# A change to a kernel

A Trainium2 kernel in raw Bass. Each change is traced through the code before it is run; then its result is given, and at the end why.

## The inputs

From the reference program:

~~~python
kernel_name = 'mk_flamingo_gated_d1_seqx_r4_92a3e9'
~~~

The reference program's inputs, by name, type and shape:

~~~text
x: float32 [16, 128, 1024]
ctx_4096: float32 [16, 128, 1024]
g_xattn: float32 [1]
g_ffn: float32 [1]
L0_xattn_Wq: float32 [128, 128]
L0_xattn_bq: float32 [128]
L0_xattn_Wk: float32 [128, 128]
L0_xattn_bk: float32 [128]
L0_xattn_Wv: float32 [128, 128]
L0_xattn_bv: float32 [128]
L0_xattn_Wo: float32 [128, 128]
L0_xattn_bo: float32 [128]
L0_ffn_gate_w: int32 [1024, 3584]
L0_ffn_gate_z: int32 [8, 3584]
L0_ffn_gate_s: float32 [8, 3584]
L0_ffn_up_w: int32 [1024, 3584]
L0_ffn_up_z: int32 [8, 3584]
L0_ffn_up_s: float32 [8, 3584]
L0_ffn_down_w: int32 [3584, 1024]
L0_ffn_down_z: int32 [28, 1024]
L0_ffn_down_s: float32 [28, 1024]
~~~

## The kernel

This version passes the check below. Parts that the changes do not touch are left out, as marked.

~~~python
import concourse.bass as bass
from concourse import mybir
from contextlib import ExitStack
def flamingo_layer(nc, x_in, ctx_in, g_xattn, g_ffn, WqT, bq, WkT, bk, WvT, bv, WoT, bo,
                   gate_w, gate_z, gate_s, up_w, up_z, up_s, down_w, down_z, down_s, out):
    fp32, fp16, bf16, i32 = mybir.dt.float32, mybir.dt.float16, mybir.dt.bfloat16, mybir.dt.int32
    ALU, ACT, AX = mybir.AluOpType, mybir.ActivationFunctionType, mybir.AxisListType
    P = 128
    B, C, T = x_in.shape
    HEADS, WIN = 8, 16
    HD = C // HEADS
    PAD = WIN // 2
    QB = 32
    KW = QB + WIN
    NJ = T // QB
    HG = 4
    GC = HG * HD
    S = 4
    JQ = NJ // S
# ... lines 20 to 33 stand in the diff
    NC = F // (P * SC)
    ROWS = B * C
    TB = 1024
    NT = ROWS // TB
    TT = TB // P
# ... lines 39 to 43 left out
    NCT = T // P
# ... lines 45 to 47 left out
    KH = NK // 2
# ... lines 49 to 52 left out
    with ctx:
        def sb(name, shape, dt, stack=ctx):
            return stack.enter_context(nc.sbuf_tensor(name, shape, dt))
        def sem(name):
            return ctx.enter_context(nc.semaphore(name))
# ... lines 58 to 62 left out
        scale = sb("scale", [P, 2, SC, 3, NK], fp32)
        def as_rows(b, n=1):
# ... lines 65 to 80 stand in the diff
        pr = sb("pr", [P, 2, 2, JQ, KW], fp32, att)
        rmax = sb("rmax", [P, 2, 2, JQ], fp32, att)
        wq = sb("wq", [P, C], fp32, att)
        wk = sb("wk", [P, C], fp32, att)
        wv = sb("wv", [P, C], fp32, att)
# ... lines 86 to 92 stand in the diff
        xr = sb("xr", [P, T], fp32, att)
        xn = sb("xn", [P, T], fp32, att)
        oT = xn
        on = as_rows(B - 1).rearrange("p (n c) -> p n c", c=C)
# ... lines 97 to 99 left out
        stats = sb("stats", [P, 2, 2, 6], fp32, att)
        mv = sb("mv", [P, 2, 2], fp32, att)
        var_eps = sb("var_eps", [P, 2], fp32, att)
# ... lines 103 to 116 stand in the diff
        w_int = sb("w_int", [P, 2, SC, 2, NK, P], fp16)
        d_int = sb("d_int", [P, 2, SC, T], fp16)
# ... lines 119 to 123 left out
        row_dram = nc.dram_tensor("rows_after_attention", (B, P, T), fp32, kind="Internal").ap()
        pair = [ctx.enter_context(nc.psum_tensor(f"bank{n}", [P, 2, HALF], fp32)) for n in range(4)]
        bank = [pair[n // 2][:, n % 2, :] for n in range(8)]
# ... lines 127 to 133 stand in the diff
        zeroed, consts_made, masks_made, gates_ready = (
# ... lines 135 to 141 stand in the diff
        stats_done, mv_done, shift_done, x_normed = (
            sem("stats_done"), sem("mv_done"), sem("shift_done"), sem("x_normed"))
        stats2_done, mv2_done, shift2_done, row_normed = (
            sem("stats2_done"), sem("mv2_done"), sem("shift2_done"), sem("row_normed"))
        residual_set = sem("residual_set")
        projected, high_taken, emptied_proj = sem("projected"), sem("high_taken"), sem("emptied_proj")
# ... lines 148 to 154 stand in the diff
        unit_ready, acc_started, summed, silu_ready, hid_ready, h_hi_ready, h_lo_ready = (
            sem("unit_ready"), sem("acc_started"), sem("summed"), sem("silu_ready"), sem("hid_ready"),
            sem("h_hi_ready"), sem("h_lo_ready"))
        down_ready, d_summed, d_scaled, d_added = (
            sem("down_ready"), sem("d_summed"), sem("d_scaled"), sem("d_added"))
        row_back = [sem(f"rows_of_block{t}_back") for t in range(NT)]
# ... lines 161 to 172 stand in the diff
        tasks = first_tasks + [t for b in range(B) for s in range(S) for part in tasks_of(b, s) for t in part]
        tasks += end_tasks
# ... lines 175 to 185 stand in the diff
        for u, kind, b in ((LAST_X, "x", B - 2), (LAST_O, "o", B - 1), (LAST_TURN, "x", B - 1)):
            last_at[u] = [(kind, b, 0), (kind, b, 1)]
        last_pair = {t: u % 4 for u, some in last_at.items() for t in some}
# ... lines 189 to 243 left out
        def _(sp):
# ... lines 245 to 249 left out
                    sp.wait_ge(x_normed, b - 1)
                sp.dma_start(rows[b % 4][:, :], x_in[b]).then_inc(x_loaded[b % 2], 16)
# ... lines 252 to 261 stand in the diff
                    sp.wait_ge(scores_ready, S * (b - 1))
                for h in range(HG):
                    for hg in range(2):
# ... lines 265 to 281 stand in the diff
                    for d in (0, KW):
# ... lines 283 to 289 stand in the diff
            load_x(1)
            for n, v in enumerate((bq, bk, bo)):
                sp.dma_start(bias[:, n:n + 1], v.rearrange("(p a) -> p a", a=1)).then_inc(bias_loaded, 16)
            for m, v in enumerate((gate_s, up_s)):
                sp.dma_start(gu_stage[m * NK:(m + 1) * NK, 0:F], v).then_inc(s_loaded, 16)
# ... lines 295 to 301 stand in the diff
                slot = n % 2
                if not first:
                    sp.wait_ge(w_cast, c * NPC + n - 1)
                if n < NGU:
                    ww, zz = ((gate_w, gate_z), (up_w, up_z))[n % 2]
                    col, k = (c * SC + n // 4) * P, n // 2 % 2 * KH
                    src = ww[k * P:(k + KH) * P, bass.ds(col, P)].rearrange("(k p) i -> p k i", p=P)
                    zrc = zz[k:k + KH, bass.ds(col, P)].partition_broadcast(P)
                else:
                    r, col = c * SC + (n - NGU) // 2, n % 2 * KH * P
                    src = down_w[bass.ds(r * P, P), col:col + KH * P].rearrange("p (k i) -> p k i", k=KH)
                    zrc = down_z[bass.ds(r, 1), col:col + KH * P].rearrange("a (k i) -> (a k) i", k=KH)\
                        .partition_broadcast(P)
                sp.dma_start(raw_w[:, slot], src).then_inc(raw_loaded[slot], 16)
                sp.dma_start(raw_z[:, slot], zrc).then_inc(raw_loaded[slot], 16)
# ... lines 317 to 325 stand in the diff
            for b in range(B):
                if b == B - 1:
# ... lines 328 to 359 left out
        def _(pool):
            nc.gpsimd.memset(minus_half[:, :], -0.5).then_inc(consts_made, 1)
# ... lines 362 to 369 stand in the diff
                pool.wait_ge(moments_ready, b + 1)
                if b:
# ... lines 372 to 387 left out
            def split_p(b, s):
# ... lines 389 to 392 left out
                src = pr[:, buf].rearrange("p g x k -> p (g x) k")
                hi, lo = halves_of_p(buf)
# ... lines 395 to 400 stand in the diff
                nc.gpsimd.tensor_tensor(raw_z[:, slot], raw_w[:, slot], raw_z[:, slot], ALU.subtract)\
                    .then_inc(zero_taken, 1)
# ... lines 403 to 433 stand in the diff
                        set_residual(b)
                    if b == B - 1 and s < N_ZERO:
                        take_zero(0, s)
# ... lines 437 to 443 stand in the diff
                nc.gpsimd.tensor_tensor(h_lo[:, q % 2, :], acc[:, q % 2, 0, :], h_hi[:, q % 2, :], ALU.subtract)\
                    .then_inc(h_lo_ready, 1)
            def add_down(c, x):
# ... lines 447 to 452 left out
                part = d_part[:, (count(0, x, False) - 1) % 2, :]
                into = oacc[:, x % NCT, x // NCT // SC % NT, :]
                nc.gpsimd.tensor_tensor(into, into, part, ALU.add).then_inc(d_added, 1)
            for n in range(N_ZERO, NGU):
                take_zero(0, n)
            def zero_sums(tile):
                if tile == 0:
                    pool.wait_ge(unit_ready, 1)
                if tile == 1:
# ... lines 462 to 468 stand in the diff
                    for at in due(c, u, 0, last):
                        take_zero(*at)
                    if first and u in ZERO_SUMS_AT:
# ... lines 472 to 483 left out
                    add_down(NC - 1, x)
# ... lines 485 to 500 stand in the diff
                        act.wait_ge(k_moved, 128 * b)
                    nc.scalar.activation(k_hl[:, 0, n * HALF:(n + 1) * HALF], src, ACT.Identity, bias=bias[:, 1:2])\
                        .then_inc(high_taken, 1)
                elif kind == "q":
                    nc.scalar.activation(q_hl[b % 2][:, 0, n * HALF:(n + 1) * HALF], src, ACT.Identity, bias=bias[:, 0:1])\
                        .then_inc(high_taken, 1)
                elif kind == "x":
                    nc.scalar.activation(xT[:, b, 0, 4 * n:4 * n + 4, :].rearrange("p k r -> p (k r)"), src,
                                         ACT.Copy, scale=XS).then_inc(high_taken, 1)
# ... lines 510 to 512 left out
            def take_pT(n):
                act.wait_ge(probs_turned, n + 1)
                for hg in range(2):
                    last = nc.scalar.activation(pT[0:2 * KW, n % 2, hg, :], turned[hg][0:2 * KW, :], ACT.Copy)
                last.then_inc(pT_ready, 1)
            def norm_x(b):
                act.wait_ge(shift_done, b + 1)
                if b:
                    act.wait_ge(projected, done("o", b - 3, 1) if b >= 3 else done("q", b - 1, 1))
                nc.scalar.activation(xn[:, :], rows[b % 4][:, :], ACT.Identity, bias=shift[:, 0:1], scale=rstd[:, 0:1])\
                    .then_inc(x_normed, 1)
# ... lines 524 to 544 left out
            for dst, src, loaded in ((wk, WkT, wk_loaded), (wq, WqT, wq_loaded), (wv, WvT, wv_loaded), (wo, WoT, wo_loaded)):
                act.dma_start(dst[:, :], src).then_inc(loaded, 16)
            act.dma_start(bv_col[:, :], bv.rearrange("(p a) -> p a", a=1)).then_inc(wo_loaded, 16)
            act.dma_start(bv_all, bv.partition_broadcast(P)).then_inc(bv_loaded, 16)
# ... lines 549 to 552 left out
            norm_x(0)
            act.wait_ge(bias_loaded, 48)
# ... lines 555 to 561 stand in the diff
            act.wait_ge(gates_ready, 1)
            act.wait_ge(bias_turned, 1)
            nc.scalar.activation(bo_sum[:, :], mixed[:, 0:1], ACT.Identity, bias=bias[:, 2:3]).then_inc(bias_summed, 1)
            act.wait_ge(bias_summed, 1)
            nc.scalar.activation(bo_g[:, :], bo_sum[:, :], ACT.Copy, scale=tanh_g[:, 0:1]).then_inc(bias_ready, 1)
            act.wait_ge(s_turned, 1)
            nc.scalar.activation(scales[:, :, 0:2, :].rearrange("p n m k -> p n (m k)"),
                                 bank[5][:, 0:F // P * 2 * NK].rearrange("p (n mk) -> p n mk", mk=2 * NK),
                                 ACT.Copy).then_inc(s_kept, 1)
            nc.scalar.activation(scales[:, :, 2, :].rearrange("p n t -> p t n"),
                                 bank[4][:, 0:NCT * (F // P)].rearrange("p (t n) -> p t n", t=NCT),
                                 ACT.Copy).then_inc(s_kept, 1)
# ... lines 574 to 596 stand in the diff
                    act.wait_ge(d_summed, count(c - 1, -1, True))
                nc.scalar.activation(scale[:, par], scales[:, bass.ds(c * SC, SC)], ACT.Copy).then_inc(scale_ready, 1)
# ... lines 599 to 661 left out
        def _(dve):
# ... lines 663 to 668 left out
            def moments_x(b):
                dve.wait_ge(x_loaded[b % 2], 16 * (b // 2 + 1))
                if b:
# ... lines 672 to 678 stand in the diff
            def soften(b, s):
# ... lines 680 to 703 stand in the diff
                    dve.wait_ge(projected, done(kind, b, n))
                    if n == 0:
                        dve.wait_ge(residual_set, b + 1)
                    row = rows[b % 4][:, n * HALF:(n + 1) * HALF]
                    nc.vector.scalar_tensor_tensor(out=row, in0=src, scalar=tanh_g[:, 0:1], in1=row,
# ... lines 709 to 722 stand in the diff
                    nc.vector.scalar_tensor_tensor(out=lo, in0=src, scalar=bias[:, 1:2], in1=hi,
                                                   op0=ALU.add, op1=ALU.subtract).then_inc(emptied_proj, 1)
                elif kind == "q":
                    hi, lo = (q_hl[b % 2][:, part, n * HALF:(n + 1) * HALF] for part in range(2))
                    nc.vector.scalar_tensor_tensor(out=lo, in0=src, scalar=bias[:, 0:1], in1=hi,
                                                   op0=ALU.add, op1=ALU.subtract).then_inc(emptied_proj, 1)
                elif kind == "x":
                    hi, lo = (xT[:, b, part, 4 * n:4 * n + 4, :].rearrange("p k r -> p (k r)") for part in range(2))
                    nc.vector.scalar_tensor_tensor(out=lo, in0=src, scalar=XS, in1=hi,
                                                   op0=ALU.mult, op1=ALU.subtract).then_inc(emptied_proj, 1)
# ... lines 733 to 735 left out
            moments_x(1)
# ... lines 737 to 764 stand in the diff
                dve.wait_ge(unit_ready, (c * NQT + q) * QG + 2 * k + m + 1)
# ... lines 766 to 819 left out
        def _(pe):
# ... lines 821 to 840 stand in the diff
                    last = nc.tensor.matmul(to[:, :], wq[:, :], xn[:, half], start=True, stop=True)
                elif kind == "t":
                    pe.wait_ge(normalized, S * b + 2 * n + 2)
# ... lines 844 to 850 stand in the diff
                    for k in range(4):
                        f = (4 * n + k) * P
                        last = nc.tensor.transpose(to[:, k * P:(k + 1) * P], xr[:, f:f + P], ident[:, :])
                last.then_inc(projected, 1)
# ... lines 855 to 866 stand in the diff
                        for of_k in range(2):
                            for jj, hg in tiles:
                                r, c = slice(GC * hg, GC * hg + GC), slice(QB * jj, QB * jj + QB)
                                t = QB * (JQ * s + JJ * jg + jj)
                                dst = score[hg][c, jg * HG * KW:(jg + 1) * HG * KW].rearrange("p (h k) -> p h k", k=KW)
                                last = nc.tensor.matmul(dst, q_hl[b % 2][r, of_q, t:t + QB], km[b % 2][r, of_k, :, t:t + KW],
                                                        start=False, stop=(jg + of_q + of_k == 3), skip_group_check=True)
                last.then_inc(scores_ready, 1)
            def turn_probs(n):
                pe.wait_ge(p_lo, n + 1)
                if n:
                    pe.wait_ge(pT_ready, n)
                for hg in range(2):
                    for x in range(JQ):
# ... lines 881 to 910 stand in the diff
            pe.wait_ge(wq_loaded, 16)
            for t in first_tasks[2:4]:
# ... lines 913 to 917 left out
            nc.tensor.matmul(mixed[:, 0:1], wo[:, :], bv_col[:, :], start=True, stop=True).then_inc(bias_turned, 1)
            pe.wait_ge(s_loaded, 48)
            for n in range(F // P):
                last = nc.tensor.transpose(bank[5][:, n * 2 * NK:(n + 1) * 2 * NK], gu_stage[0:2 * NK, n * P:(n + 1) * P],
                                           ident[0:2 * NK, 0:2 * NK])
            for n in range(NCT):
                last = nc.tensor.transpose(bank[4][:, n * (F // P):(n + 1) * (F // P)],
                                           d_stage[0:F // P, n * P:(n + 1) * P], ident[0:F // P, 0:F // P])
            last.then_inc(s_turned, 1)
            for b in range(B):
                for s in range(S):
# ... lines 929 to 950 stand in the diff
                        last = nc.tensor.matmul(dst[:, h, :], weights, rows_of(h, part),
                                                start=(part == 0), stop=(part == 1))
                return last
            def gate_up(c, u, par):
# ... lines 955 to 957 left out
                half = TT // 2
# ... lines 959 to 971 left out
            def turn_out(b, slot):
# ... lines 973 to 977 left out
                for ct_ in range(NCT):
                    last = nc.tensor.transpose(pair[slot][:, ct_ // 4, ct_ % 4 * P:(ct_ % 4 + 1) * P],
                                               oacc[:, ct_, b // TT, r:r + P], ident[:, :])
                last.then_inc(out_turned, 1)
            def one(c, par, first, last):
                for u in range(NU):
                    x = down_unit(c, u)
                    if first and u in last_at:
                        if emptied(c, u):
                            pe.wait_ge(*emptied(c, u))
                        for t in last_at[u]:
# ... lines 989 to 1004 stand in the diff
                    if u % 3 < 2:
# ... lines 1006 to 1020 left out
def kernel(**inputs):
# ... lines 1022 to 1027 left out
    for name in _INS:
# ... lines 1029 to 1031 left out
        args.append(nc.dram_tensor(f"in_{name}_dram", a.shape, _mybir.dt.from_np(a.dtype), kind="ExternalInput").ap())
    args.append(nc.dram_tensor("out_0_dram", (16, 128, 1024), _mybir.dt.float32, kind="ExternalOutput").ap())
# ... lines 1034 to 1036 left out
~~~

## The check

Each version is built for the chip and then run in the instruction-level simulator with its race detector on. The run must end, and the outputs must be finite and agree with the reference within bounds. A version can fail by a data race, a semaphore race, a deadlock, NaN or inf, wrong values, a read of memory that it has not written, or a refusal by the build. The simulator fills memory that was never written with NaN and refuses most reads of bytes that still belong to an earlier tile.

## Change 1, to the kernel above

~~~diff
--- before.py
+++ after.py
@@ -20,14 +20,10 @@
     JJ = P // QB
     JG = JQ // JJ
     HALF = 512
-    V1 = HD + 1
     EPS = 1e-5
     MASKED = -1e30
-    VW = 3
-    NV = -(-NJ // VW)
-    VSTEP = VW * QB
-    CW = T + WIN
-    VLAST = CW - VSTEP * (NV - 1)
+    VW = P // QB
+    NV = T // P
     F = gate_w.shape[1]
     NK = T // P
     SC = 2
@@ -65,16 +61,16 @@
             return xT[:, b:b + n].rearrange("p b h k r -> p (b h k r)").bitcast(fp32)
         gu_stage, d_stage = as_rows(B - 4, 4), as_rows(B - 5)
         att = ExitStack()
-        ct = sb("ct", [P, CW], fp32, att)
+        ct = sb("ct", [P, T], fp32, att)
         k_hl = sb("k_hl", [P, 2, T], fp16, att)
-        vn_hl = sb("vn_hl", [P, NV, 2, HEADS, V1], fp16, att)
+        vn_hl = sb("vn_hl", [P, NV, HEADS, 2, HD], fp16, att)
         rows = [sb("row0", [P, T], fp32, att)]
         q_hl = [sb("q_hl0", [P, 2, T], fp16, att)]
         km = [sb("km0", [P, 2, HG, T + WIN], fp16, att)]
-        vt = [sb("vt0", [P, NJ, 2, HEADS, V1], fp16, att)]
+        vt = [sb("vt0", [P, NJ, HEADS, 2, HD], fp16, att)]
         q_hl.append(sb("q_hl1", [P, 2, T], fp16, att))
         km.append(sb("km1", [P, 2, HG, T + WIN], fp16, att))
-        vt.append(sb("vt1", [P, NJ, 2, HEADS, V1], fp16, att))
+        vt.append(sb("vt1", [P, NJ, HEADS, 2, HD], fp16, att))
         rows.append(sb("row1", [P, T], fp32, att))
         p_hl = sb("p_hl", [P, 2, 2 * JQ * 2 * KW + P - 2 * KW], fp16, att)
         pT = sb("pT", [P, 2, 2, JQ * P], fp16, att)
@@ -86,7 +82,8 @@
         bias = sb("bias", [P, 3], fp32, att)
         bv_col = sb("bv_col", [P, 1], fp32, att)
         ident16 = sb("ident16", [P, P], fp16, att)
-        spread = sb("spread", [P, QB], bf16, att)
+        ones16 = sb("ones16", [P, 1], fp16, att)
+        spread = sb("spread", [P, P], bf16, att)
         window = sb("window", [P, KW], bf16, att)
         rows.append(sb("row2", [P, T], fp32, att))
         rows.append(sb("row3", [P, T], fp32, att))
@@ -103,14 +100,19 @@
         minus_half = sb("minus_half", [P, 1], fp32, att)
         rstd = sb("rstd", [P, 2], fp32, att)
         shift = sb("shift", [P, 2], fp32, att)
-        rinv = sb("rinv", [P, JG * HEADS], fp32, att)
+        rinv = sb("rinv", [P, 2, JG * HEADS], fp32, att)
+        o_sum = sb("o_sum", [P, 2, JG * HEADS, HD], fp32, att)
         bv_all = xr[:, 0:C]
-        v_pad = xr[:, C:C + HEADS * V1].bitcast(fp16).rearrange("p (a h d) -> p a h d", a=2, d=V1)
+        v_pad = xr[:, C:2 * C].bitcast(fp16).rearrange("p (h a d) -> p h a d", a=2, d=HD)
+        V_MOVES = 16 * 2 * (VW + 2)
         def halves_of_p(buf):
             at = p_hl[:, buf, 0:2 * JQ * 2 * KW].rearrange("p (x h k) -> p x h k", h=2, k=KW)
             return at[:, :, 0, :], at[:, :, 1, :]
         def slot_of(j):
             return j % VW * NV + j // VW
+        def sums_at(n):
+            at = JQ * KW + JG * HEADS * (n % 2)
+            return bank[4][:, 0:JG * HEADS] if n == S * B - 1 else score[0][:, at:at + JG * HEADS]
         att.close()
         raw_w = sb("raw_w", [P, 2, KH, P], i32)
         raw_z = sb("raw_z", [P, 2, KH, P], i32)
@@ -127,7 +129,7 @@
         proj, score, mixed = (bank[0], bank[1], bank[7]), bank[2:4], bank[6]
         turned = [half[:, :].bitcast(fp16) for half in bank[4:6]]
         all_scores = pair[1][:, :, 0:JQ * KW].rearrange("p n (j k) -> p n j k", k=KW)
-        all_mixed = mixed[:, 0:JG * HEADS * V1].rearrange("p (x d) -> p x d", d=V1)
+        all_mixed = mixed[:, 0:JG * HEADS * 2 * HD].rearrange("p (x a d) -> p x a d", a=2, d=HD)
         wv_loaded, wk_loaded, wq_loaded, wo_loaded = (
             sem("wv_loaded"), sem("wk_loaded"), sem("wq_loaded"), sem("wo_loaded"))
         bias_loaded, bv_loaded, gates_loaded = sem("bias_loaded"), sem("bv_loaded"), sem("gates_loaded")
@@ -135,7 +137,7 @@
             sem("zeroed"), sem("consts_made"), sem("masks_made"), sem("gates_ready"))
         km_zeroed = [sem("km0_zeroed"), sem("km1_zeroed")]
         bias_turned, bias_summed, bias_ready = sem("bias_turned"), sem("bias_summed"), sem("bias_ready")
-        pad_hi, pad_lo, pad_placed, ones_placed = sem("pad_hi"), sem("pad_lo"), sem("pad_placed"), sem("ones_placed")
+        pad_hi, pad_lo, pad_placed = sem("pad_hi"), sem("pad_lo"), sem("pad_placed")
         x_loaded = [sem("even_x_loaded"), sem("odd_x_loaded")]
         ctx_loaded, k_moved, v_placed, row_kept = sem("ctx_loaded"), sem("k_moved"), sem("v_placed"), sem("row_kept")
         eps_added, root_taken = [sem("eps_added"), sem("eps2_added")], [sem("root_taken"), sem("root2_taken")]
@@ -148,7 +150,8 @@
         scores_ready, max_ready, shifted, probs_ready, p_hi, p_lo = (
             sem("scores_ready"), sem("max_ready"), sem("shifted"), sem("probs_ready"), sem("p_hi"), sem("p_lo"))
         probs_turned, pT_ready, mix_ready = sem("probs_turned"), sem("pT_ready"), sem("mix_ready")
-        sums_inverted, normalized = sem("sums_inverted"), sem("normalized")
+        sums_ready, sums_inverted, mix_taken, normalized, turned_back = (
+            sem("sums_ready"), sem("sums_inverted"), sem("mix_taken"), sem("normalized"), sem("turned_back"))
         s_loaded, s_turned, s_kept = sem("s_loaded"), sem("s_turned"), sem("s_kept")
         raw_loaded = [sem("raw0_loaded"), sem("raw1_loaded")]
         zero_taken, w_cast, scale_ready = sem("zero_taken"), sem("w_cast"), sem("scale_ready")
@@ -161,12 +164,12 @@
         out_turned, out_ready = sem("out_turned"), sem("out_ready")
         stored, oacc_zeroed = sem("stored"), sem("oacc_zeroed")
         def tasks_of(b, s):
-            v, k, q = ([(kind, b + 1, n) for n in range(3 if kind == "v" else 2)] if b + 1 < B else [] for kind in "vkq")
+            v, k, q = ([(kind, b + 1, n) for n in range(2)] if b + 1 < B else [] for kind in "vkq")
             t, o = ([(kind, b - 1, n) for n in range(2)] if b else [] for kind in "to")
             x = [("x", b - 2, 0)] if b >= 2 else []
             x_end = [("x", b - 3, 1)] if b >= 3 else []
-            return ((x_end + k[:1], k[1:]), (q[:1], q[1:] + t[:1]), (v[:2], v[2:] + t[1:]), (x, o))[s]
-        first_tasks = [(kind, 0, n) for kind in "kq" for n in range(2)] + [("v", 0, n) for n in range(3)]
+            return ((x_end, k[:1], k[1:]), (q[:1], q[1:], t[:1]), (v[:1], v[1:], t[1:]), (x, o[:1], o[1:]))[s]
+        first_tasks = [(kind, 0, n) for kind in "kqv" for n in range(2)]
         end_tasks = [("x", B - 3, 1), ("t", B - 1, 0)]
         last_tasks = [("t", B - 1, 1)] + [(kind, b, n) for kind, b in (("x", B - 2), ("o", B - 1), ("x", B - 1))
                                           for n in range(2)]
@@ -175,11 +178,16 @@
         n_ring = len(tasks)
         tasks += last_tasks
         place = {t: n for n, t in enumerate(tasks)}
+        low_place = {t: n for n, t in enumerate([t for t in tasks if t[0] != "t"])}
         high_place = {t: n for n, t in enumerate([t for t in tasks if t[0] not in "ot"])}
         def done(kind, b, n):
             return place[kind, b, n] + 1
         def high_done(kind, b, n):
             return high_place[kind, b, n] + 1
+        def low_done(kind, b, n):
+            return low_place[kind, b, n] + 1
+        def bank_emptied(kind, b, n):
+            return (turned_back, 2 * b + n + 1) if kind == "t" else (emptied_proj, low_done(kind, b, n))
         LAST_MIX, LAST_T, LAST_X, LAST_O, LAST_TURN = 2, 5, 8, 11, 20
         NEXT_NORM, LAST_ADD, LAST_STD, LAST_NORM, LAST_XT = 4, 12, 13, 16, 21
         last_at = {LAST_T: [("t", B - 1, 1)]}
@@ -252,10 +260,10 @@
             def load_ctx(b):
                 if b:
                     sp.wait_ge(projected, done("k", b - 1, 1))
-                    sp.wait_ge(projected, done("v", b - 1, 2))
-                sp.dma_start(ct[:, PAD:PAD + T], ctx_in[b]).then_inc(ctx_loaded, 16)
+                    sp.wait_ge(projected, done("v", b - 1, 1))
+                sp.dma_start(ct[:, :], ctx_in[b]).then_inc(ctx_loaded, 16)
             def move_k(b):
-                sp.wait_ge(emptied_proj, done("k", b, 1))
+                sp.wait_ge(emptied_proj, low_done("k", b, 1))
                 if b < 2:
                     sp.wait_ge(km_zeroed[b % 2], 1)
                 else:
@@ -265,17 +273,20 @@
                         lo = GC * hg + HD * h
                         sp.dma_start(km[b % 2][lo:lo + HD, :, h, PAD:PAD + T], k_hl[lo:lo + HD, :, :]).then_inc(k_moved, 16)
             def place_v(b):
-                sp.wait_ge(emptied_proj, done("v", b, 2))
+                sp.wait_ge(emptied_proj, low_done("v", b, 1))
                 if b >= 2:
                     sp.wait_ge(mix_ready, S * (b - 1))
                 to = vt[b % 2]
                 for d in (0, KW):
-                    sp.dma_start(to[d:d + PAD, 1:NV], vn_hl[0:PAD, 1:NV]).then_inc(v_placed, 16)
-                    sp.dma_start(to[d + PAD:d + KW, 0:NV], vn_hl[PAD:KW, 0:NV]).then_inc(v_placed, 16)
-                    sp.dma_start(to[d:d + KW - PAD, NV:2 * NV], vn_hl[QB:QB + KW - PAD, 0:NV]).then_inc(v_placed, 16)
-                    sp.dma_start(to[d + KW - PAD:d + KW, NV:2 * NV - 1], vn_hl[QB + KW - PAD:QB + KW, 0:NV - 1])\
-                      .then_inc(v_placed, 16)
-                    sp.dma_start(to[d:d + KW, 2 * NV:NJ], vn_hl[2 * QB:2 * QB + KW, 0:NJ - 2 * NV]).then_inc(v_placed, 16)
+                    for jj in range(VW):
+                        lo, slot = QB * jj - PAD, jj * NV
+                        a, z = max(lo, 0), min(lo + KW, P)
+                        sp.dma_start(to[d + a - lo:d + z - lo, slot:slot + NV], vn_hl[a:z]).then_inc(v_placed, 16)
+                        if lo < 0:
+                            sp.dma_start(to[d:d - lo, slot + 1:slot + NV], vn_hl[P + lo:P, 0:NV - 1]).then_inc(v_placed, 16)
+                        if lo + KW > P:
+                            sp.dma_start(to[d + P - lo:d + KW, slot:slot + NV - 1], vn_hl[0:lo + KW - P, 1:NV])\
+                              .then_inc(v_placed, 16)
             def place_pads():
                 sp.wait_ge(pad_lo, 1)
                 for par in range(2):
@@ -283,7 +294,7 @@
                         sp.dma_start(vt[par][d:d + PAD, slot_of(0)], v_pad[0:PAD]).then_inc(pad_placed, 16)
                         sp.dma_start(vt[par][d + KW - PAD:d + KW, slot_of(NJ - 1)], v_pad[0:PAD]).then_inc(pad_placed, 16)
             def keep_row(b):
-                sp.wait_ge(emptied_proj, done("o", b, 1))
+                sp.wait_ge(emptied_proj, low_done("o", b, 1))
                 sp.dma_start(row_dram[b], rows[b % 4][:, :]).then_inc(row_kept, 16)
             load_x(0)
             load_ctx(0)
@@ -295,7 +306,6 @@
             sp.dma_start(d_stage[0:F // P, :], down_s).then_inc(s_loaded, 16)
             move_k(0)
             load_ctx(1)
-            sp.wait_ge(ones_placed, 4)
             place_v(0)
             place_pads()
             def load_piece(c, n, first=False):
@@ -317,9 +327,9 @@
             def first_weights(pieces):
                 for n in pieces:
                     if n == 0:
-                        sp.wait_ge(projected, done("v", B - 1, 2))
+                        sp.wait_ge(projected, done("v", B - 1, 1))
                         sp.wait_ge(k_moved, 128 * B)
-                        sp.wait_ge(v_placed, 160 * B)
+                        sp.wait_ge(v_placed, V_MOVES * B)
                         sp.wait_ge(row_kept, 16 * (B - 3))
                         sp.wait_ge(scores_ready, S * (B - 1))
                     load_piece(0, n, n < 2)
@@ -362,8 +372,7 @@
             nc.gpsimd.memset(ident[:, :], 0.0).then_inc(consts_made, 1)
             nc.gpsimd.memset(spread[:, :], 0.0).then_inc(consts_made, 1)
             nc.gpsimd.memset(window[:, :], 0.0).then_inc(consts_made, 1)
-            nc.gpsimd.memset(ct[:, 0:PAD], 0.0).then_inc(zeroed, 1)
-            nc.gpsimd.memset(ct[:, PAD + T:CW], 0.0).then_inc(zeroed, 1)
+            nc.gpsimd.memset(ones16[:, :], 1.0).then_inc(zeroed, 1)
             for buf in range(2):
                 nc.gpsimd.memset(p_hl[:, buf, 2 * JQ * 2 * KW:], 0.0).then_inc(zeroed, 1)
             def inverse_std(b, which, moments_ready, used, made):
@@ -395,6 +404,15 @@
                 nc.gpsimd.tensor_copy(hi, src).then_inc(p_hi, 1)
                 pool.wait_ge(p_hi, n + 1)
                 nc.gpsimd.tensor_tensor(lo, src, hi, ALU.subtract).then_inc(p_lo, 1)
+            def normalize(n):
+                b, s = n // S, n % S
+                pool.wait_ge(mix_taken, n + 1)
+                pool.wait_ge(sums_inverted, n + 1)
+                if b:
+                    pool.wait_ge(projected, done("t", b - 1, s // 2))
+                nc.gpsimd.tensor_tensor(on[:, JG * s:JG * (s + 1), :].rearrange("p g (h d) -> p (g h) d", d=HD),
+                                        o_sum[:, n % 2], rinv[:, n % 2].unsqueeze(2).to_broadcast([P, JG * HEADS, HD]),
+                                        ALU.mult).then_inc(normalized, 1)
             def take_zero(c, n):
                 slot = n % 2
                 pool.wait_ge(raw_loaded[slot], (c * (NPC // 2) + n // 2 + 1) * 32)
@@ -403,31 +421,28 @@
             pool.wait_ge(consts_made, 4)
             nc.gpsimd.affine_select(out=ident[:, :], in_=ident[:, :], compare_op=ALU.not_equal, fill=1.0,
                                     base=0, pattern=[[-1, P]], channel_multiplier=1).then_inc(masks_made, 1)
-            for lo in (0, GC):
-                if lo:
-                    pool.wait_ge(masks_made, 3)
-                sp_rows, win = spread[lo:lo + QB, :], window[lo:lo + QB, :]
-                nc.gpsimd.affine_select(out=sp_rows, in_=sp_rows, compare_op=ALU.not_equal, fill=1.0, base=0,
+            for jj in range(JJ):
+                if jj:
+                    pool.wait_ge(masks_made, 1 + jj)
+                at = spread[0:QB, QB * jj:QB * jj + QB]
+                nc.gpsimd.affine_select(out=at, in_=at, compare_op=ALU.not_equal, fill=1.0, base=0,
                                         pattern=[[-1, QB]], channel_multiplier=1).then_inc(masks_made, 1)
-                nc.gpsimd.affine_select(out=win, in_=win, compare_op=ALU.is_ge, fill=MASKED, base=0,
-                                        pattern=[[1, KW]], channel_multiplier=-1).then_inc(masks_made, 1)
-            for n, lo in enumerate((0, GC)):
-                pool.wait_ge(masks_made, 5 + n)
-                win = window[lo:lo + QB, :]
-                nc.gpsimd.affine_select(out=win, in_=win, compare_op=ALU.is_ge, fill=MASKED, base=WIN - 1,
-                                        pattern=[[-1, KW]], channel_multiplier=1).then_inc(masks_made, 1)
-            pool.wait_ge(masks_made, 7)
+            win = window[0:QB, :]
+            nc.gpsimd.affine_select(out=win, in_=win, compare_op=ALU.is_ge, fill=MASKED, base=0,
+                                    pattern=[[1, KW]], channel_multiplier=-1).then_inc(masks_made, 1)
+            pool.wait_ge(masks_made, 2 + JJ)
+            nc.gpsimd.affine_select(out=win, in_=win, compare_op=ALU.is_ge, fill=MASKED, base=WIN - 1,
+                                    pattern=[[-1, KW]], channel_multiplier=1).then_inc(masks_made, 1)
+            pool.wait_ge(masks_made, 3 + JJ)
             inverse_std(0, 0, mv_done, x_normed, shift_done)
             nc.gpsimd.tensor_copy(ident16[:, :], ident[:, :]).then_inc(masks_made, 1)
-            nc.gpsimd.memset(vn_hl[:, :, 0, :, HD], 1.0).then_inc(ones_placed, 1)
-            nc.gpsimd.memset(vn_hl[:, :, 1, :, HD], 0.0).then_inc(ones_placed, 1)
-            nc.gpsimd.memset(v_pad[:, 0, :, HD], 1.0).then_inc(ones_placed, 1)
-            nc.gpsimd.memset(v_pad[:, 1, :, HD], 0.0).then_inc(ones_placed, 1)
             inverse_std(1, 0, mv_done, x_normed, shift_done)
             nc.gpsimd.memset(km[1][:, :, :, :].rearrange("p a h t -> p (a h t)").bitcast(fp32), 0.0)\
                 .then_inc(km_zeroed[1], 1)
             for b in range(B):
                 for s in range(S):
+                    if S * b + s >= 3:
+                        normalize(S * b + s - 3)
                     if s == 1 and b >= 2:
                         inverse_std(b - 2, 1, mv2_done, row_normed, shift2_done)
                     if s == 2:
@@ -437,7 +452,10 @@
                     split_p(b, s)
                     if s == 3 and b + 2 < B:
                         inverse_std(b + 2, 0, mv_done, x_normed, shift_done)
+            normalize(S * B - 3)
+            normalize(S * B - 2)
             inverse_std(B - 2, 1, mv2_done, row_normed, shift2_done)
+            normalize(S * B - 1)
             def low_hidden(c, q):
                 c, q = (c - 1, NQT - 1) if q < 0 else (c, q)
                 pool.wait_ge(h_hi_ready, c * NQT + q + 1)
@@ -462,7 +480,7 @@
                     pool.wait_ge(unit_ready, 3)
                 if tile == EARLY_TILES:
                     pool.wait_ge(row_kept, 16 * B)
-                    pool.wait_ge(emptied_proj, len(tasks))
+                    pool.wait_ge(emptied_proj, len(low_place))
                 nc.gpsimd.memset(oacc[:, tile], 0.0).then_inc(oacc_zeroed, 1)
             def one(c, par, first, last):
                 for u in range(NU):
@@ -485,16 +503,17 @@
         @block.scalar
         def _(act):
             def take_high(kind, b, n):
-                if kind in "ot":
+                if kind == "o":
                     return
                 act.wait_ge(projected, done(kind, b, n))
                 src = bank_of(kind, b, n)
-                if kind == "v":
+                if kind == "t":
+                    nc.scalar.activation(oT[:, n * HALF:(n + 1) * HALF], src, ACT.Copy).then_inc(turned_back, 1)
+                elif kind == "v":
                     if n == 0 and b:
-                        act.wait_ge(v_placed, 160 * b)
-                    m = min(4, NV - 4 * n)
-                    nc.scalar.activation(vn_hl[:, 4 * n:4 * n + m, 0, :, 0:HD],
-                                         src[:, 0:m * C].rearrange("p (n h d) -> p n h d", h=HEADS, d=HD), ACT.Copy)\
+                        act.wait_ge(v_placed, V_MOVES * b)
+                    nc.scalar.activation(vn_hl[:, 4 * n:4 * n + 4, :, 0, :],
+                                         src.rearrange("p (n h d) -> p n h d", h=HEADS, d=HD), ACT.Copy)\
                         .then_inc(high_taken, 1)
                 elif kind == "k":
                     if n == 0 and b:
@@ -555,7 +574,7 @@
             for t in first_tasks[:4]:
                 take_high(*t)
             act.wait_ge(bv_loaded, 16)
-            nc.scalar.activation(v_pad[:, 0, :, 0:HD], bv_all.rearrange("p (h d) -> p h d", d=HD), ACT.Copy, scale=-1.0)\
+            nc.scalar.activation(v_pad[:, :, 0, :], bv_all.rearrange("p (h d) -> p h d", d=HD), ACT.Copy, scale=-1.0)\
                 .then_inc(pad_hi, 1)
             for t in first_tasks[4:]:
                 take_high(*t)
@@ -574,23 +593,25 @@
             for b in range(B):
                 for s in range(S):
                     n = S * b + s
-                    if s == 0 and b + 1 < B:
-                        norm_x(b + 1)
+                    behind_scores, behind_mix, behind_turn = tasks_of(b, s)
+                    for t in behind_scores:
+                        take_high(*t)
                     exp(n)
-                    before, after = tasks_of(b, s)
-                    for t in before:
+                    for t in behind_mix:
                         take_high(*t)
                     if n:
                         take_pT(n - 1)
-                    for t in after:
+                    for t in behind_turn:
                         take_high(*t)
+                    if s == 0 and b + 1 < B:
+                        norm_x(b + 1)
                     if s == 1 and b >= 2:
                         norm_row(b - 2)
                     if b == B - 1 and 1 <= s <= N_CAST:
                         cast_piece(0, s - 1, 0)
+            take_pT(S * B - 1)
             for t in end_tasks:
                 take_high(*t)
-            take_pT(S * B - 1)
             def take_scales(c, par):
                 if not isinstance(c, int) or c >= 2:
                     act.wait_ge(summed, (c - 1) * NQT * QS)
@@ -672,7 +693,7 @@
                     dve.wait_ge(shift_done, b)
                 moments(b, 0, stats_done, mv_done)
             def moments_row(b):
-                dve.wait_ge(emptied_proj, done("o", b, 1))
+                dve.wait_ge(emptied_proj, low_done("o", b, 1))
                 if b:
                     dve.wait_ge(shift2_done, b)
                 moments(b, 1, stats2_done, mv2_done)
@@ -680,24 +701,25 @@
                 n, buf = S * b + s, (S * b + s) % 2
                 dve.wait_ge(scores_ready, n + 1)
                 nc.vector.tensor_reduce(rmax[:, buf], all_scores, AX.X, ALU.max).then_inc(max_ready, 1)
+                if n >= 3:
+                    invert_sums(n - 3)
                 dve.wait_ge(max_ready, n + 1)
                 if n >= 2:
                     dve.wait_ge(p_lo, n - 1)
                 nc.vector.tensor_tensor(pr[:, buf], all_scores,
                                         rmax[:, buf].unsqueeze(3).to_broadcast([P, 2, JQ, KW]),
                                         ALU.subtract).then_inc(shifted, 1)
-            def normalize(n):
-                b, s = n // S, n % S
+            def invert_sums(n):
+                dve.wait_ge(sums_ready, n + 1)
+                if n >= 2:
+                    dve.wait_ge(normalized, n - 1)
+                nc.vector.reciprocal(rinv[:, n % 2], sums_at(n)).then_inc(sums_inverted, 1)
+            def take_mix(n):
                 dve.wait_ge(mix_ready, n + 1)
-                if n:
-                    dve.wait_ge(normalized, n)
-                nc.vector.reciprocal(rinv[:, :], all_mixed[:, :, HD]).then_inc(sums_inverted, 1)
-                dve.wait_ge(sums_inverted, n + 1)
-                if b:
-                    dve.wait_ge(projected, done("t", b - 1, s // 2))
-                nc.vector.tensor_tensor(on[:, JG * s:JG * (s + 1), :].rearrange("p g (h d) -> p (g h) d", d=HD),
-                                        all_mixed[:, :, 0:HD], rinv[:, :].unsqueeze(2).to_broadcast([P, JG * HEADS, HD]),
-                                        ALU.mult).then_inc(normalized, 1)
+                if n >= 2:
+                    dve.wait_ge(normalized, n - 1)
+                nc.vector.tensor_reduce(o_sum[:, n % 2], all_mixed.rearrange("p x a d -> p x d a"), AX.X, ALU.add)\
+                    .then_inc(mix_taken, 1)
             def take_low(kind, b, n):
                 src = bank_of(kind, b, n)
                 if kind == "o":
@@ -709,14 +731,11 @@
                                                    op0=ALU.mult, op1=ALU.add).then_inc(emptied_proj, 1)
                     return
                 if kind == "t":
-                    dve.wait_ge(projected, done(kind, b, n))
-                    nc.vector.tensor_copy(oT[:, n * HALF:(n + 1) * HALF], src).then_inc(emptied_proj, 1)
                     return
                 dve.wait_ge(high_taken, high_done(kind, b, n))
                 if kind == "v":
-                    m = min(4, NV - 4 * n)
-                    hi, lo = (vn_hl[:, 4 * n:4 * n + m, part, :, 0:HD] for part in range(2))
-                    nc.vector.tensor_tensor(lo, src[:, 0:m * C].rearrange("p (n h d) -> p n h d", h=HEADS, d=HD), hi,
+                    hi, lo = (vn_hl[:, 4 * n:4 * n + 4, :, part, :] for part in range(2))
+                    nc.vector.tensor_tensor(lo, src.rearrange("p (n h d) -> p n h d", h=HEADS, d=HD), hi,
                                             ALU.subtract).then_inc(emptied_proj, 1)
                 elif kind == "k":
                     hi, lo = (k_hl[:, part, n * HALF:(n + 1) * HALF] for part in range(2))
@@ -737,28 +756,37 @@
             for t in first_tasks:
                 take_low(*t)
             dve.wait_ge(pad_hi, 1)
-            nc.vector.scalar_tensor_tensor(out=v_pad[:, 1, :, 0:HD], in0=bv_all.rearrange("p (h d) -> p h d", d=HD),
-                                           scalar=-1.0, in1=v_pad[:, 0, :, 0:HD],
+            nc.vector.scalar_tensor_tensor(out=v_pad[:, :, 1, :], in0=bv_all.rearrange("p (h d) -> p h d", d=HD),
+                                           scalar=-1.0, in1=v_pad[:, :, 0, :],
                                            op0=ALU.mult, op1=ALU.subtract).then_inc(pad_lo, 1)
             dve.wait_ge(gates_ready, 1)
             for b in range(B):
                 for s in range(S):
                     n = S * b + s
                     soften(b, s)
+                    if n:
+                        for t in tasks_of((n - 1) // S, (n - 1) % S)[2]:
+                            take_low(*t)
+                    for t in tasks_of(b, s)[0]:
+                        take_low(*t)
                     if n >= 2:
-                        normalize(n - 2)
-                    for part in tasks_of(b, s):
-                        for t in part:
-                            take_low(*t)
+                        take_mix(n - 2)
+                    for t in tasks_of(b, s)[1]:
+                        take_low(*t)
                     if s == 0 and b >= 2:
                         moments_row(b - 2)
                     if s == 3 and b + 2 < B:
                         moments_x(b + 2)
-            normalize(S * B - 2)
+            invert_sums(S * B - 3)
+            invert_sums(S * B - 2)
+            for t in tasks_of(B - 1, S - 1)[2]:
+                take_low(*t)
+            take_mix(S * B - 2)
             for t in end_tasks:
                 take_low(*t)
             moments_row(B - 2)
-            normalize(S * B - 1)
+            take_mix(S * B - 1)
+            invert_sums(S * B - 1)
             def add_unit(c, u, par):
                 q, t, i, k, m = quarter(u)
                 n = (c * NQT + q) * QS + 2 * k + m - 2
@@ -821,20 +849,18 @@
             def project(kind, b, n):
                 to = bank_of(kind, b, n)
                 if (kind, b, n) not in last_pair and place[kind, b, n] >= len(proj):
-                    pe.wait_ge(emptied_proj, place[kind, b, n] - len(proj) + 1)
+                    pe.wait_ge(*bank_emptied(*tasks[place[kind, b, n] - len(proj)]))
                 half = slice(n * HALF, (n + 1) * HALF)
                 if kind == "v":
                     if n == 0:
                         pe.wait_ge(ctx_loaded, 16 * (b + 1))
-                    for m in range(min(4, NV - 4 * n)):
-                        at = (4 * n + m) * VSTEP
-                        many = min(P, CW - at)
-                        last = nc.tensor.matmul(to[0:many, m * C:(m + 1) * C], ct[:, at:at + many], wv[:, :],
-                                                start=True, stop=True)
+                    for m in range(4):
+                        at = (4 * n + m) * P
+                        last = nc.tensor.matmul(to[:, m * C:(m + 1) * C], ct[:, at:at + P], wv[:, :], start=True, stop=True)
                 elif kind == "k":
                     if n == 0:
                         pe.wait_ge(ctx_loaded, 16 * (b + 1))
-                    last = nc.tensor.matmul(to[:, :], wk[:, :], ct[:, PAD + n * HALF:PAD + (n + 1) * HALF],
+                    last = nc.tensor.matmul(to[:, :], wk[:, :], ct[:, half],
                                             start=True, stop=True)
                 elif kind == "q":
                     pe.wait_ge(x_normed, b + 1)
@@ -844,7 +870,7 @@
                     for g in range(4):
                         last = nc.tensor.transpose(to[:, g * P:(g + 1) * P], on[:, 4 * n + g, :], ident[:, :])
                 elif kind == "o":
-                    pe.wait_ge(emptied_proj, done("t", b, 1))
+                    pe.wait_ge(*bank_emptied("t", b, n))
                     last = nc.tensor.matmul(to[:, :], wo[:, :], oT[:, half], start=True, stop=True)
                 elif kind == "x":
                     pe.wait_ge(row_normed, b + 1)
@@ -855,12 +881,11 @@
             def scores(b, s):
                 if s == 0:
                     pe.wait_ge(k_moved, 128 * (b + 1))
-                    pe.wait_ge(emptied_proj, done("q", b, 1))
+                    pe.wait_ge(emptied_proj, low_done("q", b, 1))
                 tiles = [(jj, hg) for jj in range(JJ) for hg in range(2)]
-                for jj, hg in tiles:
-                    r, c = slice(GC * hg, GC * hg + GC), slice(QB * jj, QB * jj + QB)
-                    nc.tensor.matmul(score[hg][c, 0:JQ * KW].rearrange("p (x k) -> p x k", k=KW), spread[r, :],
-                                     window[r, :].unsqueeze(1).to_broadcast([GC, JQ, KW]),
+                for hg in range(2):
+                    nc.tensor.matmul(score[hg][:, 0:JQ * KW].rearrange("p (x k) -> p x k", k=KW), spread[:, :],
+                                     window[:, :].unsqueeze(1).to_broadcast([P, JQ, KW]),
                                      start=True, stop=False, skip_group_check=True)
                 for jg in range(JG):
                     for of_q in range(2):
@@ -881,30 +906,38 @@
                         at = (hg * JQ + x) * 2 * KW
                         last = nc.tensor.transpose(turned[hg][:, x * P:(x + 1) * P], p_hl[:, n % 2, at:at + P], ident16[:, :])
                 last.then_inc(probs_turned, 1)
+            def add_up(n):
+                pe.wait_ge(pT_ready, n + 1)
+                for jg in range(JG):
+                    for h in range(HEADS):
+                        x = jg * HEADS + h
+                        at = (jg * HG + h % HG) * P
+                        last = nc.tensor.matmul(sums_at(n)[:, x:x + 1], pT[0:2 * KW, n % 2, h // HG, at:at + P],
+                                                ones16[0:2 * KW, :], start=True, stop=True, skip_group_check=True)
+                last.then_inc(sums_ready, 1)
             def mix(n):
                 b, s = n // S, n % S
                 if s == 0:
-                    pe.wait_ge(v_placed, 160 * (b + 1))
+                    pe.wait_ge(v_placed, V_MOVES * (b + 1))
                 if n == 0:
                     pe.wait_ge(pad_placed, 128)
                     pe.wait_ge(bias_summed, 1)
                 pe.wait_ge(pT_ready, n + 1)
                 if n:
-                    pe.wait_ge(normalized, n)
+                    pe.wait_ge(mix_taken, n)
                 for jg in range(JG):
                     for h in range(HEADS):
-                        to = (jg * HEADS + h) * V1
-                        for part in range(2):
-                            for jj in range(JJ):
-                                c = slice(QB * jj, QB * jj + QB)
-                                at = (jg * HG + h % HG) * P + QB * jj
-                                last = nc.tensor.matmul(
-                                    mixed[c, to:to + V1], pT[0:2 * KW, n % 2, h // HG, at:at + QB],
-                                    vt[b % 2][0:2 * KW, slot_of(JQ * s + JJ * jg + jj), part, h, :],
-                                    start=(part == 0), stop=(part == 1))
+                        to = (jg * HEADS + h) * 2 * HD
+                        for jj in range(JJ):
+                            c = slice(QB * jj, QB * jj + QB)
+                            at = (jg * HG + h % HG) * P + QB * jj
+                            last = nc.tensor.matmul(
+                                mixed[c, to:to + 2 * HD], pT[0:2 * KW, n % 2, h // HG, at:at + QB],
+                                vt[b % 2][0:2 * KW, slot_of(JQ * s + JJ * jg + jj), h].rearrange("p a d -> p (a d)"),
+                                start=True, stop=True)
                 last.then_inc(mix_ready, 1)
-            pe.wait_ge(zeroed, 4)
-            pe.wait_ge(masks_made, 8)
+            pe.wait_ge(zeroed, 3)
+            pe.wait_ge(masks_made, 4 + JJ)
             pe.wait_ge(wk_loaded, 16)
             for t in first_tasks[:2]:
                 project(*t)
@@ -929,22 +962,29 @@
                     n = S * b + s
                     if n:
                         pe.wait_ge(shifted, n)
+                    if n >= 3:
+                        add_up(n - 3)
                     scores(b, s)
+                    behind_scores, behind_mix, behind_turn = tasks_of(b, s)
+                    for t in behind_scores:
+                        project(*t)
                     if n >= 2:
                         mix(n - 2)
-                    before, after = tasks_of(b, s)
-                    for t in before:
+                    for t in behind_mix:
                         project(*t)
                     if n == 1:
                         pe.wait_ge(s_kept, 2)
                     if n:
                         turn_probs(n - 1)
-                    for t in after:
+                    for t in behind_turn:
                         project(*t)
+            pe.wait_ge(shifted, S * B)
+            add_up(S * B - 3)
+            add_up(S * B - 2)
             mix(S * B - 2)
+            turn_probs(S * B - 1)
             for t in end_tasks:
                 project(*t)
-            turn_probs(S * B - 1)
             def integer_product(dst, weights, rows_of):
                 for h in range(2):
                     for part in range(2):
@@ -989,16 +1029,20 @@
                             project(*t)
                     if first and u == LAST_MIX:
                         mix(S * B - 1)
+                        add_up(S * B - 1)
                     if u % 3 == 2 and x is None:
                         continue
                     if first and u - 4 in last_at:
-                        pe.wait_ge(emptied_proj, done(*last_at[u - 4][-1]))
+                        pe.wait_ge(*bank_emptied(*last_at[u - 4][-1]))
                     if first and u == 0:
-                        pe.wait_ge(emptied_proj, n_ring)
+                        for t in tasks[n_ring - len(proj):n_ring]:
+                            pe.wait_ge(*bank_emptied(*t))
                     if first and u == 1:
-                        pe.wait_ge(shifted, S * B)
+                        pe.wait_ge(sums_inverted, S * B - 1)
                     if first and u == LAST_MIX + 1:
-                        pe.wait_ge(normalized, S * B)
+                        pe.wait_ge(mix_taken, S * B)
+                    if first and u == LAST_MIX + 4:
+                        pe.wait_ge(sums_inverted, S * B)
                     wait = emptied(c, u)
                     if wait:
                         pe.wait_ge(*wait)
~~~

### Trace

1. Hunks, with B=16, HD=16, QB=32, KW=48, JQ=8, JJ=4, JG=2:
- Constants: `VW`=4, `NV`=8, `V1` removed.
- Shapes: `ct` [128,1024]; `vn_hl` and `vt` become (head, half, 16).
- New tiles `ones16`, `o_sum`; `spread` [128,128]; `rinv` has two slots; `v_pad`; `V_MOVES`.
- `sums_at` points into bank 2, or bank 4 for n=63; `all_mixed` is in bank 6.
- Semaphores: `ones_placed` removed; `sums_ready`, `mix_taken`, `turned_back` added.
- `tasks_of` has three parts; new `low_done` and `bank_emptied`.
- SP: `load_ctx`, `move_k`, `place_v`, `keep_row`, `first_weights`.
- Pool: memsets, `normalize`, masks, tail, `zero_sums`.
- ACT: takes the "t" copy; loop order changes.
- DVE: `invert_sums`, `take_mix`, loop and tail.
- PE: `project`, mask matmul, `add_up`, `mix`, loop, tail, waits in `one`.

2. `place_v`. Slot m, partition p of `vn_hl` is token 128m+p, and window j=4m+jj goes to `slot_of`=8jj+m.
- jj=0: lo=-8, rows d+8..d+48 come from 0:40, and rows d..d+8 of slots 1:8 come from `vn_hl[120:128, 0:7]`.
- jj=1 and jj=2 read 24:72 and 56:104.
- jj=3: lo=88, rows d..d+40 come from 88:128, and rows d+40..d+48 of slots 24:31 come from `vn_hl[0:8, 1:8]`.
- The two gaps, slots 0 and 31, are filled by `place_pads`.
That is six DMAs × 2 × 16 = 192 = `V_MOVES`. The dropped `ones_placed` wait guarded only columns that no longer exist.

3. Start-up counts. `zeroed` gets `ones16` plus two `p_hl` memsets, 3, and PE waits for 3 before any `add_up`. `masks_made` reaches 1 (ident), 5 (four `spread` blocks), 6 and 7 (window) and 8 (`ident16`), matching `2 + JJ`, `3 + JJ` and `4 + JJ`. `ct` is wholly written by its DMA. Rows 32..127 of `spread` and `window` hold the memset zeros, so the K=128 mask matmul gives window row p%32 on partition p.

4. Values and legality.
- `mix` writes 16×32=512 columns, exactly bank 6, with single start/stop matmuls on four column tiles.
- pT rows 0:48 and 48:96 (hi and lo) meet V rows duplicated at d=0 and d=48. `take_mix` sums over a, with one PSUM input.
- `add_up` takes lhsT [96,128] against `ones16[0:96]` and gives one column per (jg, h), in the order `rinv` uses. Pad keys are summed, as the old ones column did.
- Pool `normalize` touches only `o_sum`, `rinv` and `on`, all in SBUF.
- `add_up` uses `start=True` on bank 2 before `scores`, whose mask matmul restarts the bank, so no open group loses its bits. Columns 384..416 keep their data.

5. Is `pT[m%2]` overwritten before `add_up(m)` reads it? `take_pT(m+2)` waits `probs_turned` m+3, given by `turn_probs(m+2)` in PE trip m+3, after `add_up(m)` at the head of that trip. The Trainium skill, "TensorE: Matmul & The Clock Gate", states that matmuls start and end in program order. In the tail, `add_up(61)` precedes `turn_probs(63)`, which closes that case.

6. Deadlock in the loop, tested at b=5.
- t(4,1) in PE trip 22 waits `normalized` 20, which is `normalize(19)` at Pool trip 22. That needs `sums_inverted` 20 from `soften(22)`, whose scores PE issued earlier in trip 22, and `mix_taken` 20 from DVE trip 21.
- `normalize(20)` at trip 23 waits t(4,0) of trip 21.
- `invert_sums(19)` waits `normalized` 18, from Pool trip 20.
- A ring task waits on the task three places back. DVE empties that one at the latest just after `soften(n)`, and `scores(n)` precedes all tasks of trip n.
- At b=0 the shorter lists only reach further back. q(1,0) in trip 1 finds `norm_x(1)` at the end of ACT trip 0.
No cycle forms.

7. `oT` is `xn`. ACT writes half n after `projected` for t(b-1,n), which follows both q(b+1) matmuls. o(b-1,n) waits `turned_back` 2(b-1)+n+1, the running count of "t" copies. `norm_x(b+2)` waits o(b-1,1). Slots of `o_sum` and `rinv` are reused only after `dve.wait_ge(normalized, n - 1)`.

8. Bank 2 in the loop. DVE reads the sums inside `soften(n)`, after `scores_ready` n+1, and PE's writes to bank 2 for that trip are complete by then. PE writes bank 2 again only after `pe.wait_ge(shifted, n)` of the next trip. The reciprocal sits ahead of the subtract that raises `shifted`, on a queue the PSUM page calls strict FIFO. No semaphore of the reciprocal itself is waited on by PE here, so this order rests on the queue alone.

9. Bank 2 in the tail. PE runs `pe.wait_ge(shifted, S * B)`, `add_up(S * B - 3)`, `add_up(S * B - 2)`. DVE runs `invert_sums(S * B - 3)`, then `invert_sums(S * B - 2)`.
- `add_up(61)` writes columns 400..416 and raises `sums_ready` to 62.
- `invert_sums(61)` waits `sums_ready` 62 and `normalized` 60, then reads those columns on all 128 partitions.
- `add_up(62)` writes columns 384..400 of the same bank on all 128 partitions. Its only wait is `pT_ready` 63, from ACT trip 63, which does not depend on `sums_inverted` 62.
- No earlier DVE wait implies `sums_ready` 63: the last ones on PE's work are `mix_ready` 62 and `projected` for o(14,0), both issued before `add_up(61)`.
The reciprocal is released just as the 16 matmuls of `add_up(62)` begin. The Trainium skill, "PSUM — Partial Sum Buffer", states that a TensorE write and a VectorE read on one bank × quadrant collide even on disjoint columns, and that guarding must be by bank. This pair is unordered on every schedule.

10. Remaining tail.
- t(15,0) needs `normalize(61)`, which is reachable.
- u=0 waits for the last three ring banks, and u=1 waits `sums_inverted` 63.
- `add_up(63)` writes bank 4 after `pT_ready` 64. u=3 waits `mix_taken` 64 and u=6 waits `sums_inverted` 64.
- Three things depend on left-out lines: whether ACT copies t(15,1), which pieces u=0 and u=1 need now that `normalize(63)` precedes the later `take_zero` calls, and where the FFN tiles land on the resized attention tiles.
- Space shrinks: 64+1888+2048 bytes are freed against about 2.3 KiB added.

11. Weighing. Counts, layouts, operands and loop waits close. The one fault in the printed lines is step 9: a PE write and a DVE read of bank 2 with nothing between them, at disjoint addresses. A detector that compared bytes only would let it through. The check counts PSUM bank conflicts as data races, so the forecast is a data race in the attention tail.

Verdict before the run: it fails with a data race (chance of passing: 40 in 100).

### Result

The version failed with a data race.

~~~text
PsumBankConflict: PSUM bank conflict (core 0): PE WRITE(bank1) and the earlier DVE READ(bank1) both use PSUM bank 2, partitions 0-31, and nothing orders them: the earlier instruction is DVE instruction #496 and engine PE is only synchronized with DVE instructions through #492.
Prior Instruction I-7541 : DVE Reciprocal wait:S[normalized]>=60 out=[dt.float32@rinv_set+16:[[32, 128], [1, 16]]] in=[dt.float32@bank1_set+400:[[1024, 128], [1, 16]]]  update:S[sums_inverted]++1
Current Instruction I-21918 :  PE Matmult wait:S[pT_ready]>=63 out=[dt.float32@bank1_set+384:[[1024, 128], [1, 1]]] in=[dt.float16@ones16_set:[[1, 96], [1, 1]], dt.float16@pT_set:[[4096, 96], [1, 128]]] start_tensor_calc=True stop_tensor_calc=True tile_size=(128, 128) tile_position=(0, 0) 
~~~

## Trying a fix

Step 9 found this: I-7541 is `invert_sums(61)` reading `bank1_set+400`, and I-21918 is the first matmul of `add_up(62)` at `+384`, both in PSUM bank 2. PE lacks a wait for `sums_inverted` 62; placed between the two `add_up` calls, it orders the whole bank.

~~~diff
--- before.py
+++ after.py
@@ -981,4 +981,5 @@
             pe.wait_ge(shifted, S * B)
             add_up(S * B - 3)
+            pe.wait_ge(sums_inverted, S * B - 2)
             add_up(S * B - 2)
             mix(S * B - 2)
~~~

`invert_sums(61)` raises `sums_inverted` to 62, so `add_up(62)` now starts after that read. No cycle is visible: the reciprocal needs `sums_ready` 62 and `normalized` 60, both reachable before the wait. The loop is guarded by `shifted`, and the later reuses of banks 2 and 4 by `sums_inverted` 63 and 64. What remains is the feed-forward part in left-out lines, such as the copy of t(15,1), where a hidden fault could still show. Chance of passing: 82 in 100.

The patched version passed the check.

The run confirms the cause and shows no second fault under the check; the patched version was not run on a chip. The wait cures the fault: `add_up(62)` cannot write bank 2 before `invert_sums(61)` has read it. The patch gives up their overlap, and `mix(62)` and `turn_probs(63)`, behind it in PE's queue, wait too. The rest of the change stands. The printed lines show no other place to mend.

## Why change 1 failed

The rule that decides the case is from the Trainium skill, "PSUM — Partial Sum Buffer": PSUM is guarded by bank × quadrant, not by address. In the loop the reciprocal precedes the subtract that raises `shifted`, which PE awaits before the next `add_up`; the new tail has no such wait between its two calls. By that page a chip is harmed when the two overlap in time, with `PSUM_COLLISION` and mostly wrong reads (not run).

The trace in hindsight. Step 9 decided it, with the right pair, columns and semaphore values. Its "just as" is not supported: `add_up(62)` also waits for `pT_ready` 63, which ACT raises in `take_pT(62)` after `exp(63)`, and the message names the reciprocal as the earlier of the two. The lack of order does not depend on that timing.

Step 6 is false in "DVE empties that one": a "t" bank is emptied by ACT under `turned_back`, as when t(4,1) waits for t(4,0). The conclusion of no cycle stands.

The result bears out step 11: the detector reports two accesses to one bank and the same partitions although their columns do not overlap. The patched version keeps the loop of step 8 unchanged, so the simulator accepts the order through `shifted`; for the chip it rests on the FIFO queue (not run). Step 10 left three points to left-out lines; none fails in the patched version.

To carry over. When small results are parked in spare columns of a PSUM bank, check each reader against every access by another engine to the same bank and quadrant, before or after it, not only those to the same columns. Check the tail after the loop separately, where two producers can run back to back without the wait that separates them in the loop.
